# Two transformer layers: attention plus expert FFN, rotary attention plus quantized FFN

A Trainium2 kernel in raw Bass, and a series of changes to it. Each change is traced through the code, then its result is given.

The kernel runs eight rows of 256 tokens through two layers. In section `i`, the scores, attention and expert FFN of layer 0 for row `i` are worked together with the scores, attention and FFN of layer 1 for row `i - 1`, so of these `FIRST` has only layer 0's and `TAIL` only layer 1's; each layer's norm and projections for a row come one section earlier. Every engine walks the same step list from `body` in order and runs the branches that carry its step names. The PSUM banks `side` and `ring` are used in turn, and `side_full`, `side_read`, `ring_full` and `ring_read` count their fills and reads. `acc` collects expert or FFN products and the output projection, with `acc_full` and `acc_read` counting once per use. The sync engine moves inputs, spilled tiles and outputs, and counting semaphores tie each DMA to its readers and writers.

## The inputs

The reference program's inputs, by name, type and shape:

~~~text
L0_attn_x: float32 [8, 256, 128]
L0_attn_wq: float32 [128, 128]
L0_attn_bq: float32 [128]
L0_attn_wk: float32 [32, 128]
L0_attn_bk: float32 [32]
L0_attn_wv: float32 [32, 128]
L0_attn_bv: float32 [32]
L0_attn_wo: float32 [128, 128]
L0_attn_bo: float32 [128]
L0_ffn_gate_w: float32 [128, 8]
L0_ffn_gate_up_w: float32 [8, 128, 512]
L0_ffn_down_w: float32 [8, 256, 128]
L1_attn_Wq: float32 [128, 128]
L1_attn_bq: float32 [128]
L1_attn_Wk: float32 [128, 128]
L1_attn_bk: float32 [128]
L1_attn_Wv: float32 [128, 128]
L1_attn_bv: float32 [128]
L1_attn_Wo: float32 [128, 128]
L1_ffn_w_gate: float32 [352, 128]
L1_ffn_w_up: float32 [352, 128]
L1_ffn_w_down: float32 [128, 352]
~~~

## The kernel

This version passes the check below. Parts that the changes do not touch are left out, as marked.

~~~python
from contextlib import ExitStack
import numpy as np
import concourse.bass as bass
from concourse import mybir
F32 = mybir.dt.float32
F16 = mybir.dt.float16
BF16 = mybir.dt.bfloat16
U16 = mybir.dt.uint16
U32 = mybir.dt.uint32
ALU = mybir.AluOpType
ACT = mybir.ActivationFunctionType
AX_X = mybir.AxisListType.X
P = 128
ROWS = 8
TOK = 256
QT = TOK // P
D = 128
H, HD = 16, 8
KV0 = 4
GRP = 4
SLOTS = H // GRP
E, FF = 8, 256
FC = FF // P
NF = 352
NCH = [(0, 128), (128, 128), (256, 96)]
BLK = 16
EPS = 1e-5
W_UP = 64.0
M_ONE = 1024.0
PAIRS = H // 2
SCALE = [HD ** -0.5, float(1.0 / np.sqrt(np.float32(D)))]
PRED = float(np.float32(1.0) - np.float32(2.0 ** -24))
def body(l0, l1, nxt):
    out = []
    def add(on, *step):
        if on:
            out.append(step)
    pairs = [(l0, "s", 0, n) for n in range(PAIRS)] + [(l1, "s", 1, n) for n in range(PAIRS)]
    add(l1, "keep", 1, 0)
    for n in range(QT):
        add(l1, "fg", 1, n)
        add(*pairs[n])
        add(l1, "fh", 1, n)
    left = pairs[QT:]
    used = 0
    for c in range(E * FC):
        add(l0, "moe", 0, c)
        if c < len(left):
            add(*left[c])
        if used < c:
            add(l0, "moeh", 0, used)
            used += 1
        if c < len(left) and left[c][1:] == ("s", 0, PAIRS - 1):
            add(l0, "m", 0, 0)
            add(l0, "moeh", 0, used)
            used += 1
    if used < E * FC:
        add(l0, "moeh", 0, used)
    add(l1, "m", 1, 0)
    add(nxt, "ln", 0, 0)
    add(l0, "st", 0, 0)
    add(l1, "hq", 1, 0)
    add(l0, "st", 0, 1)
    add(nxt, "xt", 0, 0)
    add(l0, "st", 0, 2)
    add(l0, "pv", 0, 0)
    add(l1, "hq", 1, 1)
# ... lines 68 to 115 left out
FRONT_STEPS = [s for s in body(False, False, True)]
FIRST = body(True, False, True)
MIDDLE = body(True, True, True)
LAST = body(True, True, False)
TAIL = body(False, True, False)
UNITS = {
# ... lines 122 to 142 left out
    def __init__(self, steps, row, before, turns):
        self.steps, self.row = steps, row
        self.plan = Plan(steps)
        self.base = {}
        for kind in UNITS:
            self.base[kind] = before[kind] // 2 + (turns * (self.plan.count[kind] // 2))
    def unit(self, kind, step, n=0):
        k = self.plan.at[kind, step] + n
        return k % 2, self.base[kind] + (k // 2 + 1)
def sections(eng):
    before = {k: 0 for k in UNITS}
    def past(section, times=1):
        for k in UNITS:
            before[k] += times * section.plan.count[k]
# ... lines 157 to 171 left out
    def __init__(self, eng, sem, in_loop):
        self.eng, self.sem, self.in_loop = eng, sem, in_loop
        self.base, self.k = 0, 0
    def section(self, steps, turn):
        self.moved = self.base + self.k
        if steps is MIDDLE:
            self.base, self.k = self.moved + turn * self.in_loop, 0
            self.after = self.moved + (ROWS - 2) * self.in_loop
        elif steps is LAST:
            assert self.k == self.in_loop, ("instructions in the loop", self.k)
            self.base, self.k = self.after, 0
        else:
            self.base, self.k = self.moved, 0
    def __call__(self, ins):
        self.k += 1
        ins.then_inc(self.sem, 1)
        self.eng.wait_ge(self.sem, self.base + self.k)
DVE_LOOP = 64
POOL_LOOP = 0
def two_layers(nc, a, out):
    with ExitStack() as ctx:
        def sb(name, shape, dt=F32):
            return ctx.enter_context(nc.sbuf_tensor(name, shape, dt))
        def ps(name, shape, dt=F32):
            return ctx.enter_context(nc.psum_tensor(name, shape, dt))
        def sem(name):
            return ctx.enter_context(nc.semaphore(name))
        def dram(name, shape, dt):
            return nc.dram_tensor(name, shape, dt, kind="Internal").ap()
# ... lines 201 to 238 left out
        kst = [sb(f"kst{l}", [P, SLOTS, TOK], F16) for l in range(2)]
        vaug = [sb("vaug0", [P, QT, KV0, 32]), sb("vaug1", [P, QT, H, 32])]
        rt1, rt2, rot = (sb(n, [P, 2, TOK]) for n in ("rt1", "rt2", "rot"))
        nm = [sb(f"nm{l}", [P, H, QT]) for l in range(2)]
# ... lines 243 to 263 left out
        f16 = [sb(f"f16_{n}", [P, NF], BF16) for n in range(4)]
        q_d = [dram(f"q_d{l}", (H, 3, HD, TOK), F16) for l in range(2)]
        k_d = [dram(f"k_d{l}", ([KV0, H][l], 3, HD, TOK), F16) for l in range(2)]
        m_d = [dram(f"m_d{l}", (2, H * QT, P), F16) for l in range(2)]
        p_d = dram("p_d", (E * QT, P), F32)
# ... lines 269 to 271 left out
        pv_read = sem("pv_read")
        acc_full, acc_read = sem("acc_full"), sem("acc_read")
        weights_in = sem("weights_in")
        wgu_split = sem("wgu_split")
# ... lines 276 to 286 left out
        qk_stored = [sem(f"qk_stored{l}") for l in range(2)]
        qk_stacked = [sem(f"qk_stacked{l}") for l in range(2)]
        rope_set = sem("rope_set")
        mhi_set = [sem(f"mhi_set{l}") for l in range(2)]
        m_stored = [sem(f"m_stored{l}") for l in range(2)]
        m_stacked = [sem(f"m_stacked{l}") for l in range(2)]
        gap_set, gap_exp, pw_set = sem("gap_set"), sem("gap_exp"), sem("pw_set")
        p_stored, p_spread = sem("p_stored"), sem("p_spread")
        sg_set, sgp_set, down_done = sem("sg_set"), sem("sgp_set"), sem("down_done")
        hq_set, xq_set = sem("hq_set"), sem("xq_set")
        out_stored = sem("out_stored")
        dve_step, pool_step = sem("dve_step"), sem("pool_step")
        x_v = a["x"].rearrange("b (q p) d -> b p q d", p=P)
        out_v = out.rearrange("b (q p) d -> b p q d", p=P)
        block = ctx.enter_context(nc.Block())
        loads = [
            (ident[:], a["ident"]), (cols[:], a["cols"]), (gate_w[:], a["gate_w"]), (iota8[:], a["iota8"]),
            (wq[0][:], a["wq0"]), (wk[0][:], a["wk0"]), (wv[0][:], a["wv0"]),
            (wgu[:], a["wgu"].rearrange("e d f -> d e f")), (bo[:], a["bo"].partition_broadcast(P)),
            (wdn[:], a["wdn"].rearrange("e (c p) d -> p (e c) d", p=P)),
            (fraw[:, 0:2, 0, :], a["w_gate"][0:256, :].rearrange("(c p) d -> p c d", p=P)),
            (fraw[0:96, 2, 0, :], a["w_gate"][256:NF, :]),
            (fraw[:, 0:2, 1, :], a["w_up"][0:256, :].rearrange("(c p) d -> p c d", p=P)),
            (fraw[0:96, 2, 1, :], a["w_up"][256:NF, :]), (draw[:], a["w_down"]),
            (wo[0][:], a["wo0"]), (wq[1][:], a["wq1"]), (wqs[:], a["wqs"]), (wk[1][:], a["wk1"]),
            (wks[:], a["wks"]), (wv[1][:], a["wv1"]), (wo[1][:], a["wo1"]),
            (ropec[:], a["ropec"]),
        ]
        WEIGHTS = 16 * len(loads)
        @block.sync
        def _(sp):
            sp.dma_start(xin[:], x_v[0]).then_inc(x_loaded, 16)
            for dst, src in loads:
                sp.dma_start(dst, src).then_inc(weights_in, 16)
            sp.dma_start(ropes[:], a["ropes"]).then_inc(out_stored, 16)
            def stack_qk(l, b, done):
                sp.wait_ge(*done)
                for src, dst, order in ((qk16[l][:, 0:2, :], q_d[l], (0, 0, 1)),
                                        (qk16[l][0:k_d[l].shape[0] * HD, 2:4, :], k_d[l], (0, 1, 0))):
                    for t, half_of in enumerate(order):
                        sp.dma_start(dst[:, t, :, :], src[:, half_of, :]).then_inc(qk_stored[l], 16)
                sp.wait_ge(qk_stored[l], 96 * b + 96)
                for r in range(GRP):
                    q_src = q_d[l].rearrange("(s r) t d n -> r (t d) s n", r=GRP)[r]
                    if l == 0:
                        k_src = k_d[0].rearrange("s t d n -> (t d) s n")
                    else:
                        k_src = k_d[1].rearrange("(s r) t d n -> r (t d) s n", r=GRP)[r]
                    for dst, src in ((kst[l], k_src), (qst[l], q_src)):
                        sp.dma_start(dst[32 * r:32 * r + 24, :, :], src).then_inc(qk_stacked[l], 16)
            def stack_m(l, b, end):
                h, v = end
                sp.wait_ge(side_read[h], v)
                sp.dma_start(m_d[l].rearrange("c p n -> p c n"), m16[l][:]).then_inc(m_stored[l], 16)
                sp.wait_ge(m_stored[l], 16 * b + 16)
                src = m_d[l].rearrange("c (s r q) n -> r c s (q n)", r=GRP, q=QT)
                for r in range(GRP):
                    sp.dma_start(qst[l][32 * r + 24:32 * r + 26, :, :], src[r]).then_inc(m_stacked[l], 16)
            for sec in sections(sp):
                i = sec.row
                for step in sec.steps:
# ... lines 348 to 351 left out
                    elif name == "pt":
                        h, v = sec.unit("side", step)
                        sp.wait_ge(side_read[h], v)
                        sp.dma_start(p_d, pT[:]).then_inc(p_stored, 16)
                        sp.wait_ge(p_stored, 16 * (i + 1) + 16)
                        sp.dma_start(pb[:], p_d.rearrange("(e q) n -> e (q n)", q=QT).partition_broadcast(P)
                                     ).then_inc(p_spread, 16)
                    elif name == "rope":
                        stack_qk(1, i, (lo_set, i + 1))
                    elif name == "m":
                        stack_m(l, i - l, sec.unit("side", step))
                    elif name == "s" and (l, n) == (0, 4):
                        if sec.steps is not LAST:
                            sp.wait_ge(xres_set, i + 1)
                            sp.dma_start(xin[:], x_v[i + 1]).then_inc(x_loaded, 16)
                    elif name == "wo" and l == 1:
                        sp.wait_ge(acc_read, 2 * (i - 1) + 2 + (0 if sec.steps is TAIL else 1))
                        sp.dma_start(out_v[i - 1], xout[:]).then_inc(out_stored, 16)
            sp.wait_ge(out_stored, 16 * ROWS + 16)
            for l in range(2):
                sp.wait_ge(qk_stored[l], 96 * ROWS)
                sp.wait_ge(m_stored[l], 16 * ROWS)
            sp.wait_ge(p_stored, 16 * ROWS)
        @block.tensor
        def _(pe):
            pe.wait_ge(weights_in, WEIGHTS)
            pe.wait_ge(fp4_weights, 1)
            for j, src in enumerate(("g", "u")):
# ... lines 380 to 388 left out
            def claim(full):
                h, v = full
                pe.wait_ge(side_read[h], v - 1)
                return side[h], side_full[h]
            def x_turned(sec, step, src, b):
                bank, full = claim(sec.unit("side", step))
                for q in range(QT):
                    last = pe.transpose(bank[:, q * P:(q + 1) * P], src[:, q, :], ident[:])
                last.then_inc(full, 1)
            def scores(sec, l, n, b):
                h, v = sec.unit("ring", ("s", l, n))
                if n == 0:
                    pe.wait_ge(qk_stacked[l], 128 * b + 128)
                pe.wait_ge(ring_read[h], v - 1)
                for q in range(QT):
                    for j in range(2):
                        s, r = divmod(2 * n + j, GRP)
                        g = slice(32 * r, 32 * r + 24)
                        last = pe.matmul(ring[h][:, j, q, :], qst[l][g, s, q * P:(q + 1) * P], kst[l][g, s, :],
                                         start=True, stop=True)
                last.then_inc(ring_full[h], 1)
            def turned_scores(sec, l, n, b):
                h, v = sec.unit("ring", ("st", l, n))
                if n == 0:
                    pe.wait_ge(m_stacked[l], 64 * b + 64)
                pe.wait_ge(ring_read[h], v - 1)
                for kt in range(QT):
                    for j in range(2):
                        s, r = divmod(2 * n + j, GRP)
                        g = slice(32 * r, 32 * r + 26)
                        last = pe.matmul(ring[h][:, j, kt, :], kst[l][g, s, kt * P:(kt + 1) * P], qst[l][g, s, :],
                                         start=True, stop=True)
                last.then_inc(ring_full[h], 1)
# ... lines 422 to 434 left out
            for sec in sections(pe):
                i = sec.row
                for step in sec.steps:
# ... lines 438 to 458 left out
                    elif name == "qk":
                        bank, full = claim(sec.unit("side", step))
                        pe.matmul(bank[:, 0:TOK], wq[0][:], xnT[0][:], start=True, stop=True)
                        pe.matmul(bank[0:KV0 * HD, TOK:2 * TOK], wk[0][:], xnT[0][:],
                                  start=True, stop=True).then_inc(full, 1)
                    elif name == "q":
# ... lines 465 to 476 left out
                    elif name == "xqt":
                        pe.wait_ge(xq_set, i + 1)
                        x_turned(sec, step, xq, i)
                    elif name == "s":
# ... lines 481 to 490 left out
                    elif name == "pv":
                        lone = sec.steps is TAIL or sec.steps is FIRST
                        if sec.steps is FIRST:
                            before = 0
                        elif l == 0:
                            before = 2 + 4 * (i - 1)
                        else:
                            before = 4 + 4 * (i - 1) if sec.steps is not TAIL else 2 * (2 * ROWS - 1)
                        pv(sec, l, n, b, before + n // 2)
                    elif name == "moe":
                        if n == 0:
                            pe.wait_ge(xT16_set, i + 1)
                        bank, full = claim(sec.unit("side", step))
                        e, f = divmod(n, FC)
                        for j in range(2):
                            at = e * 2 * FF + j * FF + f * P
                            o = bank[:, j * TOK:(j + 1) * TOK]
                            pe.matmul(o, wgu16[:, 0, at:at + P], xT16[:, 0, :], start=True, stop=False)
                            pe.matmul(o, wgu16[:, 0, at:at + P], xT16[:, 1, :], start=False, stop=False)
                            last = pe.matmul(o, wgu16[:, 1, at:at + P], xT16[:, 0, :], start=False, stop=True)
                        last.then_inc(full, 1)
                    elif name == "moeh":
                        h, v = sec.unit("side", ("moe", 0, n))
                        pe.wait_ge(side_read[h], v)
                        if n == 0 and sec.steps is not FIRST:
                            pe.wait_ge(acc_read, 1 + 2 * (i - 1))
                        for q in range(QT):
                            last = pe.matmul(acc[:, q * D:(q + 1) * D], hT[:, n % 2, q * P:(q + 1) * P], wdn[:, n, :],
                                             start=(n == 0 and q == 0), stop=False, skip_group_check=True)
                        last.then_inc(down_done, 1)
                    elif name == "fg":
# ... lines 522 to 525 left out
                    elif name == "hqt":
                        pe.wait_ge(hq_set, 2 * (i - 1) + n + 1)
                        bank, full = claim(sec.unit("side", step))
                        for c, (lo, w) in enumerate(NCH):
                            last = pe.transpose(bank[0:w, c * P:(c + 1) * P], hq[:, n, lo:lo + w], ident[:])
                        last.then_inc(full, 1)
                    elif name == "ot":
                        if n == 0:
                            if sec.steps is FIRST:
                                done = 2
                            elif sec.steps is TAIL:
                                done = 4 * ROWS
                            else:
                                done = (4 if l == 0 else 6) + 4 * (i - 1)
                            pe.wait_ge(pv_read, done)
                        bank, full = claim(sec.unit("side", step))
# ... lines 542 to 549 left out
                    elif name == "wo":
                        if l == 1:
                            pe.wait_ge(acc_read, 2 * i if sec.steps is not TAIL else 2 * ROWS - 1)
                            if sec.steps is not TAIL:
                                pe.wait_ge(acc_read, 2 * i)
                            for q in range(QT):
                                h, v = sec.unit("side", ("hqt", 1, q))
                                pe.wait_ge(side_read[h], v)
                                for c, (lo, w) in enumerate(NCH):
                                    last = pe.matmul(acc[:, q * D:(q + 1) * D], hqT[0:w, q, c, :], wdT[0:w, c, :],
                                                     start=(q == 0 and c == 0), stop=False, skip_group_check=True)
                        h, v = sec.unit("side", ("at", l, 0))
                        pe.wait_ge(side_read[h], v)
                        for q in range(QT):
                            last = pe.matmul(acc[:, q * D:(q + 1) * D], attnT[l][:, q * P:(q + 1) * P], wo[l][:],
                                             start=False, stop=True, skip_group_check=True)
                        last.then_inc(acc_full, 1)
                    elif name == "even" and ("side", step) in sec.plan.at:
                        h, v = sec.unit("side", step)
                        pe.wait_ge(side_read[h], v - 1)
                        pe.transpose(side[h][:, 0:P], ident[:], ident[:]).then_inc(side_full[h], 1)
        @block.scalar
        def _(act):
# ... lines 573 to 581 left out
            def filled(unit):
                h, v = unit
                act.wait_ge(side_full[h], v)
                return side[h], side_read[h]
            for sec in sections(act):
                i = sec.row
                for step in sec.steps:
# ... lines 589 to 598 left out
                    elif name == "qk":
                        bank, _ = filled(sec.unit("side", step))
                        act.wait_ge(qk_stored[0], 96 * (i + 1))
                        act.activation(qk16[0][:, 0, :], bank[:, 0:TOK], ACT.Identity, bias=bq[0])
                        act.activation(qk16[0][0:KV0 * HD, 2, :], bank[0:KV0 * HD, TOK:2 * TOK], ACT.Identity,
                                       bias=bk[0]).then_inc(hi_set[0], 1)
                    elif name == "rope":
# ... lines 606 to 608 left out
                    elif name == "rt":
                        act.wait_ge(gap_set, i + 2)
                        act.activation(rw[:, 1, :], rw[:, 0, :], ACT.Exp).then_inc(gap_exp, 1)
                    elif name == "pt":
                        bank, read = filled(sec.unit("side", step))
                        act.wait_ge(p_stored, 16 * (i + 1))
                        act.activation(pT[:], bank[0:E * QT, 0:P], ACT.Copy).then_inc(read, 1)
                    elif name == "m":
                        bank, _ = filled(sec.unit("side", step))
                        act.activation(m16[l][:, 0, :], bank[0:H * QT, 0:P], ACT.Copy,
                                       scale=1.0 / M_ONE).then_inc(mhi_set[l], 1)
                    elif name == "st":
                        h, v = sec.unit("ring", step)
                        g, gv = sec.unit("group", ("pv", l, n // 2))
                        act.wait_ge(ring_full[h], v)
                        if n % 2 == 0:
                            act.wait_ge(group_done[g], gv - 1)
                        j = 2 * (n % 2)
                        act.activation(ex[:, g, j:j + 2, :, :], ring[h][:], ACT.Exp,
# ... lines 628 to 636 left out
                    elif name == "moe":
                        bank, _ = filled(sec.unit("side", step))
                        if not (sec.steps is FIRST and n < 2):
                            act.wait_ge(sgp_set, E * FC * i + n - 1)
                        act.activation(sg[:, n % 2, :], bank[:, 0:TOK], ACT.Silu,
                                       scale=1.0 / W_UP).then_inc(sg_set, 1)
                    elif name == "fg":
                        bank, read = filled(sec.unit("side", step, 0))
                        act.activation(sgf[:, n, :], bank[:, 0:NF], ACT.Silu).then_inc(read, 1)
                    elif name == "hqt":
                        bank, read = filled(sec.unit("side", step))
                        act.wait_ge(acc_read, 2 * i - 1)
                        act.activation(hqT[:, n, 0:2, :], bank[:, 0:2 * P].rearrange("p (c t) -> p c t", c=2),
                                       ACT.Copy)
                        act.activation(hqT[0:96, n, 2, :], bank[0:96, 2 * P:3 * P], ACT.Copy).then_inc(read, 1)
                    elif name == "xqt":
                        bank, read = filled(sec.unit("side", step))
                        act.activation(xqT[:], bank[:, 0:TOK], ACT.Copy).then_inc(read, 1)
        @block.gpsimd
        def _(pool):
            link = Chain(pool, pool_step, POOL_LOOP)
            link(pool.memset(half[:], -0.5))
            pool.memset(kst[0][:], M_ONE)
            pool.memset(kst[1][:], M_ONE)
            for l in range(2):
                link(pool.memset(vaug[l][:], 0.0))
            pool.memset(vaug[0][:, :, :, HD:HD + 1], 1.0)
            pool.memset(vaug[1][:, :, :, HD:HD + 1], 1.0).then_inc(consts_set, 1)
            pool.wait_ge(weights_in, WEIGHTS)
            for sec in sections(pool):
                i = sec.row
                link.section(sec.steps, i - 1)
                for step in sec.steps:
                    name, l, n = step
                    if name == "ln":
                        b = i + 1 if l == 0 else i
                        pool.wait_ge(stats_set[l], b + 1)
                        pool.tensor_tensor(rstd[l][:], veps[l][:], half[:], ALU.pow).then_inc(rstd_set[l], 1)
                    elif name == "xt" and l == 0:
                        h, v = sec.unit("side", step)
                        pool.wait_ge(side_read[h], v)
                        pool.tensor_tensor(xT16[:, 1, :], xnT[0][:], xT16[:, 0, :], ALU.subtract).then_inc(xT16_set, 1)
                    elif name == "moe":
                        if n == 0:
                            pool.wait_ge(p_spread, 16 * i + 16)
                            pool.wait_ge(x_loaded, 16 * i + 16)
                            if sec.steps is not FIRST:
                                pool.wait_ge(acc_read, 2 * i - 1)
                            for q in range(QT):
                                last = pool.tensor_tensor(xres[:, q, :], xin[:, q, :], bo[:], ALU.add)
                            last.then_inc(xres_set, 1)
                        pool.wait_ge(sg_set, E * FC * i + n + 1)
                        if n >= 2:
                            h, v = sec.unit("side", ("moe", 0, n - 2))
                            pool.wait_ge(side_read[h], v)
                        pool.tensor_tensor(sgp[:, n % 2, :], sg[:, n % 2, :], pb[:, n // FC, :],
                                           ALU.mult).then_inc(sgp_set, 1)
                    elif name == "keep":
                        pool.wait_ge(acc_read, 2 * i - 1)
                        pool.tensor_tensor(unused[:, 2:3], half[:, 0:1], half[:, 0:1], ALU.add)
                        pool.tensor_copy(xkeep[:], x1[:]).then_inc(xkeep_set, 1)
                    elif name == "rope":
                        for j in range(2):
                            h, v = sec.unit("side", ("q", 1, j))
                            pool.wait_ge(side_read[h], v)
                        pool.tensor_tensor(rot[:], rt1[:], rt2[:], ALU.add).then_inc(rope_set, 1)
                        pool.wait_ge(hi_set[1], i + 1)
                        pool.wait_ge(rope_set, i + 1)
                        pool.tensor_tensor(qk16[1][:, 1:4:2, :], rot[:], qk16[1][:, 0:4:2, :],
                                           ALU.subtract).then_inc(lo_set, 1)
        @block.vector
        def _(dve):
            link = Chain(dve, dve_step, DVE_LOOP)
            def quantize(dst, src, w, parts=P, done=None):
                nb = w // BLK
                def blocks(t):
                    return t.rearrange("p (n k) -> p n k", k=BLK)
                def flat(t):
                    return t[0:parts, 0:w]
                am, rs = fam[0:parts, 0:nb], frs[0:parts, 0:nb]
                link(dve.tensor_reduce(am, blocks(src), AX_X, ALU.max, apply_absolute_value=True))
                link(dve.tensor_scalar(am, am, 1.0 / 6.0, 1e-12, ALU.mult, ALU.max))
                link(dve.reciprocal(rs, am))
                link(dve.scalar_tensor_tensor(blocks(flat(fv)), blocks(src), PRED,
                                              rs[:, :, None].broadcast_to([parts, nb, BLK]), ALU.mult, ALU.mult))
                v, d, m, c = (flat(t) for t in f16)
                upper = flat(fv).bitcast(U16).rearrange("p (n t) -> p n t", t=2)[:, :, 1]
                link(dve.tensor_scalar(v.bitcast(U16), upper, 1, None, ALU.bitwise_or))
                link(dve.tensor_scalar(m, v, 2.0, -2.0, ALU.min, ALU.max))
                link(dve.tensor_scalar(m, m, 1.5 * 2.0 ** 22, -1.5 * 2.0 ** 22, ALU.add, ALU.add))
                link(dve.tensor_scalar(d.bitcast(U16), v.bitcast(U16), 0x20, None, ALU.add))
                link(dve.tensor_scalar(d.bitcast(U16), d.bitcast(U16), 0xFFC0, None, ALU.bitwise_and))
                link(dve.tensor_scalar(c, d, 2.0, -2.0, ALU.min, ALU.max))
                link(dve.tensor_tensor(d, d, c, ALU.subtract))
                link(dve.tensor_tensor(m, m, d, ALU.add))
                last = dve.tensor_tensor(blocks(dst), blocks(m), am[:, :, None].broadcast_to([parts, nb, BLK]),
                                         ALU.mult)
                if done is None:
                    link(last)
                else:
                    last.then_inc(done[0], 1)
                    dve.wait_ge(done[0], done[1])
            dve.wait_ge(weights_in, WEIGHTS)
            dve.wait_ge(out_stored, 16)
            for j in range(2):
                for c, (lo, w) in enumerate(NCH):
                    quantize(fqt[0:w, 3 * j + c, :], fraw[0:w, c, j, :], D, w)
            quantize(dq[:], draw[:], NF, done=(fp4_weights, 1))
            dve.wait_ge(wgu_split, 1)
            dve.scalar_tensor_tensor(wgu16[:, 1, :], wgu[:], W_UP, wgu16[:, 0, :], ALU.mult,
                                     ALU.subtract).then_inc(wgu_split, 1)
            dve.wait_ge(consts_set, 1)
            def filled(unit):
                h, v = unit
                dve.wait_ge(side_full[h], v)
                return side[h], side_read[h]
            def settle():
                dve.memset(unused[:, 0:1], 0.0)
            def layernorm(l, src, b):
                for q in range(QT):
                    link(dve.bn_stats(stats[:, q, :], src[:, q, :]))
                for q in range(QT):
                    settle()
                    link(dve.bn_aggr(mv[l][:, q, :], stats[:, q, :]))
                dve.tensor_scalar(veps[l][:], mv[l][:, :, 1], EPS, None, ALU.add).then_inc(stats_set[l], 1)
                dve.wait_ge(rstd_set[l], b + 1)
                for q in range(QT):
                    last = dve.tensor_scalar(xn[l][:, q, :], src[:, q, :], mv[l][:, q, 0:1], rstd[l][:, q:q + 1],
                                             ALU.subtract, ALU.mult)
                last.then_inc(xn_set[l], 1)
            def route():
                for q in range(QT):
                    settle()
                    link(dve.max(mx[:, q, :], lg[:, q, :]))
                    settle()
                    link(dve.max_index(mi[:, q, :], mx[:, q, :], lg[:, q, :]))
                link(dve.tensor_copy(mif[:], mi[:, :, 0:2]))
                dve.tensor_tensor(rw[:, 0, :], mx[:, :, 1], mx[:, :, 0], ALU.subtract).then_inc(gap_set, 1)
# ... lines 775 to 788 left out
            for sec in sections(dve):
                i = sec.row
                link.section(sec.steps, i - 1)
                for step in sec.steps:
                    name, l, n = step
                    b = i - l
                    if name == "ln":
                        if l == 0:
                            dve.wait_ge(x_loaded, 16 * (i + 1) + 16)
                            layernorm(0, xin, i + 1)
                        else:
                            dve.wait_ge(acc_full, 1 if sec.steps is FIRST else 2 * i)
                            if sec.steps is not FIRST:
                                dve.wait_ge(xkeep_set, i)
                            last = dve.tensor_tensor(x1[:], acc[:, 0:TOK].rearrange("p (q d) -> p q d", q=QT),
                                                     xres[:], ALU.add)
                            last.then_inc(acc_read, 1)
                            dve.wait_ge(acc_read, 1 if sec.steps is FIRST else 2 * i)
                            layernorm(1, x1, i)
                    elif name == "rt":
# ... lines 809 to 815 left out
                    elif name == "v":
                        w = [KV0, H][l]
                        bank, read = filled(sec.unit("side", step))
                        dve.tensor_copy(vaug[l][:, :, :, 0:HD],
                                        bank[:, 0:QT * w * HD].rearrange("p (q h d) -> p q h d", q=QT, d=HD)
                                        ).then_inc(read, 1)
                    elif name == "qk":
                        weigh(i + 1)
                        bank, read = filled(sec.unit("side", step))
                        kh = KV0 * HD
                        dve.wait_ge(hi_set[0], i + 2)
                        t = qk16[0]
# ... lines 828 to 831 left out
                    elif name == "q":
                        bank, read = filled(sec.unit("side", step))
                        bias, bias_s = ((bq[1], bqs), (bk[1], bks))[n]
                        if n == 0 and sec.steps is not FIRST:
                            dve.wait_ge(rope_set, i)
                        link(dve.scalar_tensor_tensor(rt1[:, n, :], bank[:, 0:TOK], bias, ropec[:], ALU.add, ALU.mult))
                        dve.scalar_tensor_tensor(rt2[:, n, :], bank[:, TOK:2 * TOK], bias_s, ropes[:],
                                                 ALU.add, ALU.mult).then_inc(read, 1)
                    elif name == "xq":
                        dve.wait_ge(xn_set[1], i + 1)
                        quantize(xq[:].rearrange("p q d -> p (q d)"), xn[1][:].rearrange("p q d -> p (q d)"),
                                 QT * D, done=(xq_set, i + 1))
                    elif name == "s":
                        h, v = sec.unit("ring", step)
                        dve.wait_ge(ring_full[h], v)
                        dve.tensor_reduce(nm[l][:, 2 * n:2 * n + 2, :], ring[h][:], AX_X, ALU.max,
                                          negate=True).then_inc(ring_read[h], 1)
                    elif name == "m":
                        bank, read = filled(sec.unit("side", step))
                        dve.wait_ge(mhi_set[l], b + 1)
                        dve.scalar_tensor_tensor(m16[l][:, 1, :], bank[0:H * QT, 0:P], 1.0 / M_ONE, m16[l][:, 0, :],
                                                 ALU.mult, ALU.subtract).then_inc(read, 1)
                    elif name == "moeh":
                        h, v = sec.unit("side", ("moe", 0, n))
                        dve.wait_ge(sgp_set, E * FC * i + n + 1)
                        if not (sec.steps is FIRST and n < 2):
                            dve.wait_ge(down_done, E * FC * i + n - 1)
                        dve.tensor_tensor(hT[:, n % 2, :], side[h][:, TOK:2 * TOK], sgp[:, n % 2, :],
                                          ALU.mult).then_inc(side_read[h], 1)
                    elif name == "fh":
                        h, v = sec.unit("side", ("fg", 1, n), 0)
                        dve.wait_ge(side_read[h], v)
                        bank, read = filled(sec.unit("side", ("fg", 1, n), 1))
                        dve.tensor_tensor(hf[:, n, :], bank[:, 0:NF], sgf[:, n, :], ALU.mult).then_inc(read, 1)
                    elif name == "hq":
                        h, v = sec.unit("side", ("fg", 1, n), 1)
                        dve.wait_ge(side_read[h], v)
                        quantize(hq[:, n, :], hf[:, n, :], NF, done=(hq_set, 2 * (i - 1) + n + 1))
                    elif name == "ot":
                        bank, read = filled(sec.unit("side", step))
                        heads = bank[:].rearrange("p (h c) -> p h c", c=32)
                        link(dve.reciprocal(rden[:, 2 * l + n, :], heads[:, :, HD]))
                        dve.tensor_tensor(attn[l][:, n, :].rearrange("p (h d) -> p h d", d=HD), heads[:, :, 0:HD],
                                          rden[:, 2 * l + n, :, None].broadcast_to([P, H, HD]), ALU.mult).then_inc(read, 1)
                    elif name == "wo" and l == 1:
                        dve.wait_ge(acc_full, 2 * i + 1 if sec.steps is not TAIL else 2 * ROWS)
                        dve.wait_ge(xkeep_set, i)
                        dve.wait_ge(out_stored, 16 * i)
                        dve.tensor_tensor(xout[:], acc[:, 0:TOK].rearrange("p (q d) -> p q d", q=QT), xkeep[:],
                                          ALU.add).then_inc(acc_read, 1)
                    elif name == "even" and ("side", step) in sec.plan.at:
                        bank, read = filled(sec.unit("side", step))
                        dve.tensor_scalar(unused[:, 1:2], bank[:, 0:1], 0.0, None, ALU.add).then_inc(read, 1)
def kernel(**inputs):
    import concourse.bacc as _bacc
    from concourse.bass_utils import run_bass_kernel_spmd as _run
    a = {k: np.asarray(v) for k, v in inputs.items()}
    swap = np.arange(D).reshape(-1, 2)[:, ::-1].reshape(-1)
    cols = np.zeros((P, 8), np.float32)
    cols[:, 0], cols[:, 1] = a["L0_attn_bq"], a["L1_attn_bq"]
    cols[:KV0 * HD, 2], cols[:, 3] = a["L0_attn_bk"], a["L1_attn_bk"]
    cols[:, 4] = np.repeat(a["L0_attn_bv"].reshape(KV0, 1, HD), H // KV0, axis=1).reshape(-1)
    cols[:, 5] = a["L1_attn_bv"]
    cols[:, 6], cols[:, 7] = a["L1_attn_bq"][swap], a["L1_attn_bk"][swap]
    exps = -np.arange(0, HD, 2).astype(np.float32) / HD
    freqs = np.float32(10000.0) ** exps
    ang = np.arange(TOK, dtype=np.float32)[:, None] * freqs[None, :]
    c4, s4 = np.cos(ang).astype(np.float32), np.sin(ang).astype(np.float32)
    ropec = np.tile(np.repeat(c4.T, 2, axis=0), (H, 1))
    ropes = np.tile(np.stack([-s4.T, s4.T], axis=1).reshape(HD, TOK), (H, 1))
    arrays = {
        "x": a["L0_attn_x"], "wq0": a["L0_attn_wq"].T, "wk0": a["L0_attn_wk"].T, "wv0": a["L0_attn_wv"].T,
        "wo0": a["L0_attn_wo"].T, "bo": a["L0_attn_bo"], "gate_w": a["L0_ffn_gate_w"],
        "wgu": a["L0_ffn_gate_up_w"], "wdn": a["L0_ffn_down_w"],
        "wq1": a["L1_attn_Wq"].T, "wqs": a["L1_attn_Wq"].T[:, swap], "wk1": a["L1_attn_Wk"].T,
        "wks": a["L1_attn_Wk"].T[:, swap], "wv1": a["L1_attn_Wv"].T, "wo1": a["L1_attn_Wo"].T,
        "w_gate": a["L1_ffn_w_gate"], "w_up": a["L1_ffn_w_up"], "w_down": a["L1_ffn_w_down"],
        "cols": cols, "ropec": ropec, "ropes": ropes, "ident": np.eye(P, dtype=np.float32),
        "iota8": np.tile(np.arange(E, dtype=np.float32), (P, 1)),
    }
    nc = _bacc.Bacc("TRN2", target_bir_lowering=False, num_devices=1)
    arrays = {k: np.ascontiguousarray(v) for k, v in arrays.items()}
    aps = {k: nc.dram_tensor(f"in_{k}_dram", v.shape, mybir.dt.from_np(v.dtype), kind="ExternalInput").ap()
           for k, v in arrays.items()}
    out = nc.dram_tensor("out_0_dram", (ROWS, TOK, D), F32, kind="ExternalOutput").ap()
# ... lines 917 to 920 left out
~~~

## The check

Each version is built for the chip and then run in the instruction-level simulator with its race detector on. The run must end, and the outputs must be finite and agree with the reference within bounds. A version can fail by a data race (a PSUM bank conflict among them), a semaphore race, a deadlock, NaN or inf, wrong values, a read of memory that it has not written, or a refusal by the build. The simulator fills memory that was never written with NaN and refuses most reads of bytes that still belong to an earlier tile.

## Change 1, to the kernel above

~~~diff
--- before.py
+++ after.py
@@ -367,7 +367,7 @@
                     elif name == "wo" and l == 1:
                         sp.wait_ge(acc_read, 2 * (i - 1) + 2 + (0 if sec.steps is TAIL else 1))
                         sp.dma_start(out_v[i - 1], xout[:]).then_inc(out_stored, 16)
-            sp.wait_ge(out_stored, 16 * ROWS + 16)
+            sp.wait_ge(out_stored, 16 * ROWS)
             for l in range(2):
                 sp.wait_ge(qk_stored[l], 96 * ROWS)
                 sp.wait_ge(m_stored[l], 16 * ROWS)
~~~

The sync engine's closing wait on `out_stored` is lowered from `16 * ROWS + 16` to `16 * ROWS`. Two things are to be checked: whether `out_stored` at `16 * ROWS` implies that the last store from `xout` has landed, given every DMA that increments it, and whether the run's end is ordered after that store by this wait or another.

`out_stored` receives 16 from `sp.dma_start(ropes[:], a["ropes"])` and 16 from each store of `out_v[i - 1]`. The output has `ROWS` = 8 rows, each stored once, so nine DMAs bring the count to 144. The new target is 16 × 8 = 128, which the `ropes` load and the first seven stores already supply. The eighth store, of row 7 in `TAIL`, is not included in that count.

For the run's end, the waits after this one are on `qk_stored`, `m_stored` and `p_stored`, which count other DMAs. The vector engine's `dve.wait_ge(out_stored, 16 * i)` reaches 128 in `TAIL`, with `i` = 8, but it stands ahead of the write of `xout` that the eighth store reads, so it cannot cover that store.

The sync engine therefore passes its closing wait while the last store is in flight, and no engine waits for the step from 128 to 144. The program can end before row 7 has landed, and those last increments of `out_stored` are left unordered with the end.

Verdict: it fails with a semaphore race.

Result: the version failed with a semaphore race.

~~~text
SemaphoreRace: The program ends on core 0 but no engine of the core is ordered after these semaphore increments. Wait for each on core 0 before the program ends (a plain Pool drain also waits for Pool's own DMAs):
  semaphore $153 out_stored: SP (I-287) (incremented it to 144)
~~~

## Change 2, to the kernel above

~~~diff
--- before.py
+++ after.py
@@ -293,7 +293,7 @@
         gap_set, gap_exp, pw_set = sem("gap_set"), sem("gap_exp"), sem("pw_set")
         p_stored, p_spread = sem("p_stored"), sem("p_spread")
         sg_set, sgp_set, down_done = sem("sg_set"), sem("sgp_set"), sem("down_done")
-        hq_set, xq_set = sem("hq_set"), sem("xq_set")
+        hq_set, ffn_done, xq_set = sem("hq_set"), sem("ffn_done"), sem("xq_set")
         out_stored = sem("out_stored")
         dve_step, pool_step = sem("dve_step"), sem("pool_step")
         x_v = a["x"].rearrange("b (q p) d -> b p q d", p=P)
@@ -310,7 +310,7 @@
             (fraw[0:96, 2, 1, :], a["w_up"][256:NF, :]), (draw[:], a["w_down"]),
             (wo[0][:], a["wo0"]), (wq[1][:], a["wq1"]), (wqs[:], a["wqs"]), (wk[1][:], a["wk1"]),
             (wks[:], a["wks"]), (wv[1][:], a["wv1"]), (wo[1][:], a["wo1"]),
-            (ropec[:], a["ropec"]),
+            (ropec[:], a["ropec"]), (ropes[:], a["ropes"]),
         ]
         WEIGHTS = 16 * len(loads)
         @block.sync
@@ -318,7 +318,6 @@
             sp.dma_start(xin[:], x_v[0]).then_inc(x_loaded, 16)
             for dst, src in loads:
                 sp.dma_start(dst, src).then_inc(weights_in, 16)
-            sp.dma_start(ropes[:], a["ropes"]).then_inc(out_stored, 16)
             def stack_qk(l, b, done):
                 sp.wait_ge(*done)
                 for src, dst, order in ((qk16[l][:, 0:2, :], q_d[l], (0, 0, 1)),
@@ -367,7 +366,7 @@
                     elif name == "wo" and l == 1:
                         sp.wait_ge(acc_read, 2 * (i - 1) + 2 + (0 if sec.steps is TAIL else 1))
                         sp.dma_start(out_v[i - 1], xout[:]).then_inc(out_stored, 16)
-            sp.wait_ge(out_stored, 16 * ROWS + 16)
+            sp.wait_ge(out_stored, 16 * ROWS)
             for l in range(2):
                 sp.wait_ge(qk_stored[l], 96 * ROWS)
                 sp.wait_ge(m_stored[l], 16 * ROWS)
@@ -558,6 +557,7 @@
                                 for c, (lo, w) in enumerate(NCH):
                                     last = pe.matmul(acc[:, q * D:(q + 1) * D], hqT[0:w, q, c, :], wdT[0:w, c, :],
                                                      start=(q == 0 and c == 0), stop=False, skip_group_check=True)
+                            last.then_inc(ffn_done, 1)
                         h, v = sec.unit("side", ("at", l, 0))
                         pe.wait_ge(side_read[h], v)
                         for q in range(QT):
@@ -615,6 +615,7 @@
                         act.activation(pT[:], bank[0:E * QT, 0:P], ACT.Copy).then_inc(read, 1)
                     elif name == "m":
                         bank, _ = filled(sec.unit("side", step))
+                        act.wait_ge(m_stored[l], 16 * b)
                         act.activation(m16[l][:, 0, :], bank[0:H * QT, 0:P], ACT.Copy,
                                        scale=1.0 / M_ONE).then_inc(mhi_set[l], 1)
                     elif name == "st":
@@ -645,7 +646,7 @@
                         act.activation(sgf[:, n, :], bank[:, 0:NF], ACT.Silu).then_inc(read, 1)
                     elif name == "hqt":
                         bank, read = filled(sec.unit("side", step))
-                        act.wait_ge(acc_read, 2 * i - 1)
+                        act.wait_ge(ffn_done, i - 1)
                         act.activation(hqT[:, n, 0:2, :], bank[:, 0:2 * P].rearrange("p (c t) -> p c t", c=2),
                                        ACT.Copy)
                         act.activation(hqT[0:96, n, 2, :], bank[0:96, 2 * P:3 * P], ACT.Copy).then_inc(read, 1)
@@ -692,7 +693,11 @@
                         pool.tensor_tensor(sgp[:, n % 2, :], sg[:, n % 2, :], pb[:, n // FC, :],
                                            ALU.mult).then_inc(sgp_set, 1)
                     elif name == "keep":
-                        pool.wait_ge(acc_read, 2 * i - 1)
+                        pool.wait_ge(acc_read, 2 * (i - 1) + (0 if sec.steps is TAIL else 0))
+                        if sec.steps is TAIL:
+                            pool.wait_ge(acc_read, 2 * ROWS - 1)
+                        else:
+                            pool.wait_ge(acc_read, 2 * i - 1)
                         pool.tensor_tensor(unused[:, 2:3], half[:, 0:1], half[:, 0:1], ALU.add)
                         pool.tensor_copy(xkeep[:], x1[:]).then_inc(xkeep_set, 1)
                     elif name == "rope":
~~~

The `ropes` load moves to `weights_in`, the final `out_stored` target drops by 16, `ffn_done` gates `hqT`, an `m_stored` wait is added before `m16`, and the "keep" wait is split. Two things are to be checked: whether every vector-engine wait on `out_stored` is reachable from the remaining increments, and whether `ffn_done` at `i - 1` covers all earlier reads of `hqT`.

After the diff `ropes` raises `weights_in`, so `out_stored` is raised only by the stores of `out_v[i - 1]`. Two vector-engine waits keep their old counts: `dve.wait_ge(out_stored, 16)` before the first `quantize`, and `dve.wait_ge(out_stored, 16 * i)` in "wo".

The first of them stands ahead of every section. The earliest store is in section 1 and waits for `acc_read` at 2 × 0 + 2 + 1 = 3. `acc_read` is raised by the vector engine's own "ln" and "wo" steps, which follow the prologue wait. The vector engine needs a store, the store needs the vector engine, and `out_stored` stays at 0. The tensor engine is held too, since `fp4_weights` comes from the last `quantize`. The "wo" wait has the same fault, asking for 16 at `i` = 1 before any store, but it lies later and is never reached.

`ffn_done` rises once per section, after the last matmul that reads `hqT`, so `i - 1` covers sections 1 to `i - 1`. That place holds, but the run stops before it.

Verdict: it deadlocks.

Result: the version deadlocked.

~~~text
DeadlockException: Deadlock detected!
simulate(): machine quiescent with 41 timeline(s) still parked — deadlock:
  core 0 I-2003: parked on SemWait { wait: SyncWait { sync_type: semaphore, id: 116, ant_name: Some("fp4_turned"), wait_mode: sem_ge_imm, wait_value: Some(1), wait_reg: None }, receive_overhead_ns: 8 }
  core 0 I-2005: parked on DeviceAcquire { device: Engine { engine: Activation, component: WAIT_STAGE }, role: OTHER, parts: DeviceParts { mask: 65535, mode: 0 } }
  core 0 I-2007: parked on DeviceAcquire { device: Engine { engine: Activation, component: WAIT_STAGE }, role: OTHER, parts: DeviceParts { mask: 65535, mode: 0 } }
  core 0 I-2008: parked on DeviceAcquire { device: Engine { engine: Activation, component: WAIT_STAGE }, role: OTHER, parts: DeviceParts { mask: 65535, mode: 0 } }
[cut]
~~~

## Change 3, to the kernel above

~~~diff
--- before.py
+++ after.py
@@ -45,17 +45,22 @@
     used = 0
     for c in range(E * FC):
         add(l0, "moe", 0, c)
+        fresh = used
+        if used < c:
+            add(l0, "hid", 0, used)
+            used += 1
         if c < len(left):
             add(*left[c])
-        if used < c:
-            add(l0, "moeh", 0, used)
-            used += 1
+        if fresh < used:
+            add(l0, "down", 0, fresh)
         if c < len(left) and left[c][1:] == ("s", 0, PAIRS - 1):
+            add(l0, "hid", 0, used)
             add(l0, "m", 0, 0)
-            add(l0, "moeh", 0, used)
+            add(l0, "down", 0, used)
             used += 1
     if used < E * FC:
-        add(l0, "moeh", 0, used)
+        add(l0, "hid", 0, used)
+        add(l0, "down", 0, used)
     add(l1, "m", 1, 0)
     add(nxt, "ln", 0, 0)
     add(l0, "st", 0, 0)
@@ -509,7 +514,7 @@
                             pe.matmul(o, wgu16[:, 0, at:at + P], xT16[:, 1, :], start=False, stop=False)
                             last = pe.matmul(o, wgu16[:, 1, at:at + P], xT16[:, 0, :], start=False, stop=True)
                         last.then_inc(full, 1)
-                    elif name == "moeh":
+                    elif name == "down":
                         h, v = sec.unit("side", ("moe", 0, n))
                         pe.wait_ge(side_read[h], v)
                         if n == 0 and sec.steps is not FIRST:
@@ -851,7 +856,7 @@
                         dve.wait_ge(mhi_set[l], b + 1)
                         dve.scalar_tensor_tensor(m16[l][:, 1, :], bank[0:H * QT, 0:P], 1.0 / M_ONE, m16[l][:, 0, :],
                                                  ALU.mult, ALU.subtract).then_inc(read, 1)
-                    elif name == "moeh":
+                    elif name == "hid":
                         h, v = sec.unit("side", ("moe", 0, n))
                         dve.wait_ge(sgp_set, E * FC * i + n + 1)
                         if not (sec.steps is FIRST and n < 2):
~~~

The "moeh" step is split into "hid" for the vector engine and "down" for the tensor engine, with "hid" placed ahead of the neighbouring "s" or "m" step. Two things are to be checked: whether the new order lets every wait on `sgp_set`, `side_read`, `ring_full` and `down_done` be met without a cycle, and whether each `hT` half is written and read under matching chunk numbers.

Each pass of the loop except 0 and 6 now lists "moe" c, "hid" c-1, the "s" step if one is left, then "down" c-1. At c = 5, "hid" 5, "m" and "down" 5 follow. Passes 1 to 5 give chunks 0 to 4, passes 7 to 15 give 6 to 14, and the end gives 15, so all sixteen chunks get both steps.

"hid" n waits for `sgp_set` at `E * FC * i + n + 1`, raised at "moe" n, and for `down_done` at `E * FC * i + n - 1`, raised by "down" n-2. Both stand earlier in the list. "down" n waits for the `side_read` that "hid" n raises, also earlier. "s" waits for scores that the tensor engine issues at the same step, and "hid" now precedes it without needing them. Each of these waits points backward or to the same step, so no circle forms.

"hid" n writes `hT[:, n % 2, :]` and "down" n reads that half after the `side_read` of unit ("moe", 0, n). The half's earlier reader is "down" n-2, which the `down_done` count includes; at n = 0 of a later row, `16 * i - 1` includes the previous row's "down" 14.

Verdict: it passes the check.

Result: the version passed the check.

## Change 4, to the kernel above

This one passes the check and is taken as given; a later change starts from it.

~~~diff
--- before.py
+++ after.py
@@ -692,7 +692,11 @@
                         pool.tensor_tensor(sgp[:, n % 2, :], sg[:, n % 2, :], pb[:, n // FC, :],
                                            ALU.mult).then_inc(sgp_set, 1)
                     elif name == "keep":
-                        pool.wait_ge(acc_read, 2 * i - 1)
+                        pool.wait_ge(acc_read, 2 * (i - 1) + (0 if sec.steps is TAIL else 0))
+                        if sec.steps is TAIL:
+                            pool.wait_ge(acc_read, 2 * ROWS - 1)
+                        else:
+                            pool.wait_ge(acc_read, 2 * i - 1)
                         pool.tensor_tensor(unused[:, 2:3], half[:, 0:1], half[:, 0:1], ALU.add)
                         pool.tensor_copy(xkeep[:], x1[:]).then_inc(xkeep_set, 1)
                     elif name == "rope":
~~~

## Change 5, on top of change 4

~~~diff
--- before.py
+++ after.py
@@ -293,7 +293,7 @@
         gap_set, gap_exp, pw_set = sem("gap_set"), sem("gap_exp"), sem("pw_set")
         p_stored, p_spread = sem("p_stored"), sem("p_spread")
         sg_set, sgp_set, down_done = sem("sg_set"), sem("sgp_set"), sem("down_done")
-        hq_set, xq_set = sem("hq_set"), sem("xq_set")
+        hq_set, ffn_done, xq_set = sem("hq_set"), sem("ffn_done"), sem("xq_set")
         out_stored = sem("out_stored")
         dve_step, pool_step = sem("dve_step"), sem("pool_step")
         x_v = a["x"].rearrange("b (q p) d -> b p q d", p=P)
@@ -310,7 +310,7 @@
             (fraw[0:96, 2, 1, :], a["w_up"][256:NF, :]), (draw[:], a["w_down"]),
             (wo[0][:], a["wo0"]), (wq[1][:], a["wq1"]), (wqs[:], a["wqs"]), (wk[1][:], a["wk1"]),
             (wks[:], a["wks"]), (wv[1][:], a["wv1"]), (wo[1][:], a["wo1"]),
-            (ropec[:], a["ropec"]),
+            (ropec[:], a["ropec"]), (ropes[:], a["ropes"]),
         ]
         WEIGHTS = 16 * len(loads)
         @block.sync
@@ -318,7 +318,6 @@
             sp.dma_start(xin[:], x_v[0]).then_inc(x_loaded, 16)
             for dst, src in loads:
                 sp.dma_start(dst, src).then_inc(weights_in, 16)
-            sp.dma_start(ropes[:], a["ropes"]).then_inc(out_stored, 16)
             def stack_qk(l, b, done):
                 sp.wait_ge(*done)
                 for src, dst, order in ((qk16[l][:, 0:2, :], q_d[l], (0, 0, 1)),
@@ -367,7 +366,7 @@
                     elif name == "wo" and l == 1:
                         sp.wait_ge(acc_read, 2 * (i - 1) + 2 + (0 if sec.steps is TAIL else 1))
                         sp.dma_start(out_v[i - 1], xout[:]).then_inc(out_stored, 16)
-            sp.wait_ge(out_stored, 16 * ROWS + 16)
+            sp.wait_ge(out_stored, 16 * ROWS)
             for l in range(2):
                 sp.wait_ge(qk_stored[l], 96 * ROWS)
                 sp.wait_ge(m_stored[l], 16 * ROWS)
@@ -615,6 +614,7 @@
                         act.activation(pT[:], bank[0:E * QT, 0:P], ACT.Copy).then_inc(read, 1)
                     elif name == "m":
                         bank, _ = filled(sec.unit("side", step))
+                        act.wait_ge(m_stored[l], 16 * b)
                         act.activation(m16[l][:, 0, :], bank[0:H * QT, 0:P], ACT.Copy,
                                        scale=1.0 / M_ONE).then_inc(mhi_set[l], 1)
                     elif name == "st":
@@ -741,7 +741,6 @@
                     last.then_inc(done[0], 1)
                     dve.wait_ge(done[0], done[1])
             dve.wait_ge(weights_in, WEIGHTS)
-            dve.wait_ge(out_stored, 16)
             for j in range(2):
                 for c, (lo, w) in enumerate(NCH):
                     quantize(fqt[0:w, 3 * j + c, :], fraw[0:w, c, j, :], D, w)
@@ -880,7 +879,7 @@
                     elif name == "wo" and l == 1:
                         dve.wait_ge(acc_full, 2 * i + 1 if sec.steps is not TAIL else 2 * ROWS)
                         dve.wait_ge(xkeep_set, i)
-                        dve.wait_ge(out_stored, 16 * i)
+                        dve.wait_ge(out_stored, 16 * (i - 1))
                         dve.tensor_tensor(xout[:], acc[:, 0:TOK].rearrange("p (q d) -> p q d", q=QT), xkeep[:],
                                           ALU.add).then_inc(acc_read, 1)
                     elif name == "even" and ("side", step) in sec.plan.at:
~~~

The `ropes` load moves to `weights_in`, the `out_stored` waits are lowered or removed to match, `ffn_done` is declared, and the scalar engine waits on `m_stored` before writing `m16`. Two things are to be checked: whether `out_stored` at `16 * (i - 1)` proves the previous store has read `xout`, and whether `m_stored` at `16 * b` is the count due at each "m" step.

`ropes` now stands in `loads`, so `WEIGHTS` grows from 16 × 23 to 16 × 24 = 384, and `dve.wait_ge(weights_in, WEIGHTS)` covers it before any "q" step. `out_stored` is left with the eight stores alone: 128 in all, which is the closing target `16 * ROWS`. When the vector engine reaches "wo" in section `i`, sections 1 to `i - 1` have each issued one store of 16. The wait for `16 * (i - 1)` therefore needs every one of them complete, from 0 at `i` = 1 to 112 in `TAIL`, and a completed store has read `xout`.

Each "m" step leads `stack_m` to store `m16[l]` once, adding 16 to `m_stored[l]`. Rows 0 to `b - 1` give `16 * b`, so the scalar engine writes row `b` only after the earlier stores have read the buffer. Those stores belong to earlier sections, so the wait can be met. The vector engine writes the other half after `mhi_set`, which follows this wait.

`ffn_done` is declared here but is neither raised nor awaited, and "hqt" keeps its wait on `acc_read`.

Verdict: it passes the check.

Result: the version passed the check.

## Change 6, on top of change 5

~~~diff
--- before.py
+++ after.py
@@ -557,6 +557,7 @@
                                 for c, (lo, w) in enumerate(NCH):
                                     last = pe.matmul(acc[:, q * D:(q + 1) * D], hqT[0:w, q, c, :], wdT[0:w, c, :],
                                                      start=(q == 0 and c == 0), stop=False, skip_group_check=True)
+                            last.then_inc(ffn_done, 1)
                         h, v = sec.unit("side", ("at", l, 0))
                         pe.wait_ge(side_read[h], v)
                         for q in range(QT):
@@ -645,7 +646,7 @@
                         act.activation(sgf[:, n, :], bank[:, 0:NF], ACT.Silu).then_inc(read, 1)
                     elif name == "hqt":
                         bank, read = filled(sec.unit("side", step))
-                        act.wait_ge(acc_read, 2 * i - 1)
+                        act.wait_ge(ffn_done, i - 1)
                         act.activation(hqT[:, n, 0:2, :], bank[:, 0:2 * P].rearrange("p (c t) -> p c t", c=2),
                                        ACT.Copy)
                         act.activation(hqT[0:96, n, 2, :], bank[0:96, 2 * P:3 * P], ACT.Copy).then_inc(read, 1)
@@ -889,6 +890,8 @@
     import concourse.bacc as _bacc
     from concourse.bass_utils import run_bass_kernel_spmd as _run
     a = {k: np.asarray(v) for k, v in inputs.items()}
+    heads = np.arange(D).reshape(KV0, H // KV0, HD)
+    order0 = heads.reshape(H // KV0, KV0, HD).transpose(1, 0, 2).reshape(-1)
     swap = np.arange(D).reshape(-1, 2)[:, ::-1].reshape(-1)
     cols = np.zeros((P, 8), np.float32)
     cols[:, 0], cols[:, 1] = a["L0_attn_bq"], a["L1_attn_bq"]
@@ -904,7 +907,7 @@
     ropes = np.tile(np.stack([-s4.T, s4.T], axis=1).reshape(HD, TOK), (H, 1))
     arrays = {
         "x": a["L0_attn_x"], "wq0": a["L0_attn_wq"].T, "wk0": a["L0_attn_wk"].T, "wv0": a["L0_attn_wv"].T,
-        "wo0": a["L0_attn_wo"].T, "bo": a["L0_attn_bo"], "gate_w": a["L0_ffn_gate_w"],
+        "wo0": a["L0_attn_wo"].T[order0], "bo": a["L0_attn_bo"], "gate_w": a["L0_ffn_gate_w"],
         "wgu": a["L0_ffn_gate_up_w"], "wdn": a["L0_ffn_down_w"],
         "wq1": a["L1_attn_Wq"].T, "wqs": a["L1_attn_Wq"].T[:, swap], "wk1": a["L1_attn_Wk"].T,
         "wks": a["L1_attn_Wk"].T[:, swap], "wv1": a["L1_attn_Wv"].T, "wo1": a["L1_attn_Wo"].T,
~~~

The tensor engine increments `ffn_done` after the `hqT` matmuls, the scalar engine's "hqt" step waits on it instead of `acc_read`, and the rows of `wo0` are permuted by `order0`. Two things are to be checked: whether `ffn_done` at `i - 1` covers earlier reads of `hqT`, and whether the permuted rows of `wo0` match the head order in `attnT[0]`.

`last.then_inc(ffn_done, 1)` sits on the final matmul that reads `hqT` in the layer 1 "wo" step, once per section. Matmuls complete in program order, so this increment covers all six that read the buffer. Section `i` asks for `i - 1`, which is the total of sections 1 to `i - 1`, and this place holds.

In layer 0, partition `8 * h + d` of `qk16[0]` goes to `q_d` as head `h`, and `scores` takes head `2 * n + j` with `s, r = divmod(2 * n + j, GRP)`. "ot" writes `attn[l]` as `(h d)` with heads in bank order, and `cols[:, 4]` repeats each key-value head's bias over four consecutive heads. Features thus stand in the order h = 4s + r. The "wo" matmul contracts row f of `attnT[0]` with row f of `wo[0]`.

`order0` transposes the 4 × 4 grid of heads, so position 1 now carries head 4's rows and position 4 carries head 1's. Only heads 0, 5, 10 and 15 stay in place. The diff reorders nothing that writes `attnT[0]`, so twelve heads meet the wrong weights and the error passes through `x1` into the output.

Verdict: it gives wrong values.

Result: the version gave wrong values.

~~~text
output 0 (8, 256, 128): relative error 4.655e-01 (under 2e-2 is asked for); farthest at (1, 38, 86): -4.9104790687561035 for 4.352662086486816
~~~

## Change 7, on top of change 5

~~~diff
--- before.py
+++ after.py
@@ -557,6 +557,7 @@
                                 for c, (lo, w) in enumerate(NCH):
                                     last = pe.matmul(acc[:, q * D:(q + 1) * D], hqT[0:w, q, c, :], wdT[0:w, c, :],
                                                      start=(q == 0 and c == 0), stop=False, skip_group_check=True)
+                            last.then_inc(ffn_done, 1)
                         h, v = sec.unit("side", ("at", l, 0))
                         pe.wait_ge(side_read[h], v)
                         for q in range(QT):
@@ -645,7 +646,7 @@
                         act.activation(sgf[:, n, :], bank[:, 0:NF], ACT.Silu).then_inc(read, 1)
                     elif name == "hqt":
                         bank, read = filled(sec.unit("side", step))
-                        act.wait_ge(acc_read, 2 * i - 1)
+                        act.wait_ge(ffn_done, i - 1)
                         act.activation(hqT[:, n, 0:2, :], bank[:, 0:2 * P].rearrange("p (c t) -> p c t", c=2),
                                        ACT.Copy)
                         act.activation(hqT[0:96, n, 2, :], bank[0:96, 2 * P:3 * P], ACT.Copy).then_inc(read, 1)
@@ -692,11 +693,7 @@
                         pool.tensor_tensor(sgp[:, n % 2, :], sg[:, n % 2, :], pb[:, n // FC, :],
                                            ALU.mult).then_inc(sgp_set, 1)
                     elif name == "keep":
-                        pool.wait_ge(acc_read, 2 * (i - 1) + (0 if sec.steps is TAIL else 0))
-                        if sec.steps is TAIL:
-                            pool.wait_ge(acc_read, 2 * ROWS - 1)
-                        else:
-                            pool.wait_ge(acc_read, 2 * i - 1)
+                        pool.wait_ge(acc_read, 2 * i - 1)
                         pool.tensor_tensor(unused[:, 2:3], half[:, 0:1], half[:, 0:1], ALU.add)
                         pool.tensor_copy(xkeep[:], x1[:]).then_inc(xkeep_set, 1)
                     elif name == "rope":
~~~

The tensor engine increments `ffn_done` after the `hqT` matmuls, the scalar engine's "hqt" step waits on it instead of `acc_read`, and "keep" returns to one `acc_read` wait. Two things are to be checked: whether `ffn_done` at `i - 1` covers the previous row's reads of `hqT`, and whether `acc_read` at `2 * i - 1` orders "keep" correctly in every section, `TAIL` included.

The layer 1 "wo" step runs `QT` × 3 = 6 matmuls on `hqT`, and the new `last.then_inc(ffn_done, 1)` is on the last of them. The Trainium skill page "TensorE: Matmul & The Clock Gate" states that matmuls complete in program order, so one increment stands for all six reads. The step runs once per section from 1 to 8. "hqt" in section `i` waits for `i - 1`, hence for every earlier section's reads: 0 at `i` = 1 and 7 in `TAIL`. The awaited increment comes from the section before, which needs nothing from this "hqt", so the wait can be met.

For "keep", `acc_read` is 1 after `FIRST`, and each later section `i` before `TAIL` raises it to `2 * i` in "ln" and `2 * i + 1` in "wo". `2 * i - 1` is therefore reached by the end of section `i - 1`, after `x1` was written and, from `i` = 2 on, `xkeep` read there. In `TAIL` `i` is 8 and the target is 15, the count that `LAST` leaves. The next write of `x1` waits for `xkeep_set` at `i`, so the copy is ordered on both sides.

Verdict: it passes the check.

Result: the version passed the check.
